# A change to a kernel

A Trainium2 kernel in raw Bass. Each change is traced through the code before it is run; then its result is given, and at the end why.

## The kernel

This version passes the check below. Parts that the changes do not touch are left out, as marked.

~~~python
import math
from contextlib import ExitStack
import numpy as np
import concourse.bass as bass
from concourse import mybir
F32 = mybir.dt.float32
F32R = mybir.dt.float32r
BF16 = mybir.dt.bfloat16
ALU = mybir.AluOpType
ACT = mybir.ActivationFunctionType
AX = mybir.AxisListType.X
BATCH, SEQ, DIM, HEADS, EXPERTS = 8, 512, 512, 16, 8
P = 128
HEAD_DIM = DIM // HEADS
TILES = SEQ // P
GROUPS = DIM // P
PER = P // HEAD_DIM
NG = BATCH * GROUPS
SLOTS = TILES * PER
NS = NG * SLOTS
# ... lines 21 to 29 left out
SELF_MAX = (0, 1, 5)
CROSS_MAX, CROSS_MAX_FIRST = (1, 0), (0, 1, 7)
SELF_LEAD, CROSS_LEAD = 24, 22
def split_slot(n):
    return n // SLOTS, n // PER % TILES, n % PER
def rows_of(j):
    return slice(HEAD_DIM * j, HEAD_DIM * j + HEAD_DIM)
def tile_of(k):
    return slice(P * k, P * k + P)
# ... lines 39 to 45 left out
        self.nc, self.at, self.end = nc, start, end
# ... lines 47 to 51 left out
class Shared:
    def __init__(self, nc, ctx):
        sb = Place(nc, CONSTANTS, OPERANDS)
        self.bank = [ctx.enter_context(nc.psum_tensor(f"bank{i}", [P, 512], F32)) for i in range(8)]
# ... lines 56 to 60 left out
        self.memory_done = ctx.enter_context(nc.semaphore("memory_done"))
# ... lines 62 to 110 left out
class SelfPhase:
    def __init__(self, nc, ctx, t):
        def sem(name):
            return ctx.enter_context(nc.semaphore(name))
# ... lines 115 to 119 left out
        self.raw = [sb(f"raw{i}", [P, SEQ]) for i in range(GROUPS)]
        sb = Place(nc, STAGE, STACKS)
        self.stage = [sb(f"stage{i}", [P, 4, SEQ]) for i in range(2)]
        sb = Place(nc, STACKS, TOP)
        self.memory, self.relu = sb("memory", [P, 2, SEQ]), sb("relu", [P, SEQ])
        self.kq = [sb(f"qk{r}", [P, 2, PER, SEQ], F32R) for r in range(3)]
# ... lines 126 to 128 left out
        self.negmax = [sb(f"self_negmax{i}", [P, PER * TILES]) for i in range(2)]
# ... lines 130 to 135 left out
        self.raw_landed = [sem(f"raw_landed{c}") for c in range(GROUPS)]
        self.kq_landed = [[sem(f"qk_landed{r}_{j}") for j in range(PER)] for r in range(3)]
# ... lines 138 to 141 left out
        self.pe_st, self.pe_mx, self.pe_pv = sem("pe_self_scores_t"), sem("pe_self_scores"), sem("pe_self_pv")
        self.pe_q, self.pe_k, self.pe_k2 = sem("pe_q"), sem("pe_k"), sem("pe_k2")
        self.pe_tot, self.pe_t1, self.pe_t2 = sem("pe_self_total"), sem("pe_self_sums_t"), sem("pe_self_inverse_t")
        self.pe_sh = sem("pe_self_negmax_t")
        self.act_exp, self.act_copied = sem("act_self_exp"), sem("act_self_copied")
        self.act_q, self.act_k, self.act_k2 = sem("act_q"), sem("act_k"), sem("act_k2")
        self.act_tot, self.act_raw, self.act_sh = sem("act_self_total"), sem("act_self_raw"), sem("act_self_shift")
        self.dve_max, self.dve_sh = sem("dve_self_max"), sem("dve_self_shift")
        self.pool_mask, self.pool_add, self.pool_ones = sem("pool_self_mask"), sem("pool_self_add"), sem("pool_qk_ones")
        self.dve_xt, self.dve_w, self.dve_bias = sem("dve_xt"), sem("dve_w"), sem("dve_bias")
        self.dve_k = sem("dve_k")
        self.dve_q, self.dve_norm = sem("dve_q"), sem("dve_self_norm")
SELF_SLOTS = range(-3 * SLOTS, NS + SLOTS)
ROUND_AT = {NS - 2: -1, NS: 0, NS + 7: 1, NS + 12: 2}
PRELUDE, LOADS = NS - 35, NS - 19
# ... lines 157 to 159 left out
def self_tensor(pe, s, second, third, cw, sh):
    pe.wait_ge(sh.const, CONSTS)
    pe.wait_ge(s.pool_ones, 3)
    for n in SELF_SLOTS:
# ... lines 164 to 166 left out
        if 0 <= n < NS:
            first = kt * P
            q0 = min(first, SEQ - 256)
            kq, bank = s.kq[g % 3], sh.bank[2 + n % 2]
# ... lines 171 to 202 left out
        if kt == 2 and j == 1 and 0 <= g + 1 < NG:
            d, n16 = g + 1, PER * TILES
# ... lines 205 to 218 left out
def self_scores(pe, s, sh, m):
    g, j, qt = split_slot(m)
    kq, bank = s.kq[g % 3], sh.bank[SELF_MAX[m % 3]]
# ... lines 222 to 226 left out
    pe.matmul(bank[:, 0:max(keys, 256)], kq[0:96, 0, j, tile_of(qt)], kq[0:96, 1, j, 0:max(keys, 256)],
              start=True, stop=True).then_inc(s.pe_mx, 1)
def self_weighted(pe, s, sh, step):
    g, kt = divmod(step, TILES)
    first, pt = kt * P, s.pt[step % 3]
# ... lines 232 to 240 left out
def self_project(pe, s, sh, g, i):
    b, h = divmod(g, GROUPS)
    which, c = divmod(i, GROUPS)
    bank = sh.bank[6 if which == K else 7]
    col = which * DIM + h * P
    if c == 0:
# ... lines 247 to 253 left out
        elif which == K2:
            pe.wait_ge(s.dve_q, 2 * g + 2)
# ... lines 256 to 264 left out
    if c == GROUPS - 1:
        done.then_inc((s.pe_q, s.pe_k, s.pe_k2)[which], 1)
def self_scalar(act, s, second, third, sh):
    act.wait_ge(s.dve_bias, 2)
    for n in SELF_SLOTS:
# ... lines 270 to 290 left out
        if kt == 1 and j == 1 and 0 <= g - 1 < NG:
# ... lines 292 to 294 left out
            act.activation(s.total[:, :], sh.bank[6][:, :], ACT.Copy).then_inc(s.act_tot, 1)
        if kt == 1 and j == 2 and 0 <= g - 1 < NG:
# ... lines 297 to 299 left out
            act.activation(s.y_raw[:, :], sh.bank[4][:, :], ACT.Copy).then_inc(s.act_raw, 1)
        if kt == 2 and j == 0 and 0 <= g < NG:
# ... lines 302 to 304 left out
            act.activation(s.added[:, :, 0:P], s.pt[TILES * g % 3][:, :, 0:P], ACT.Copy).then_inc(s.act_copied, 1)
        if kt == 1 and j == 3 and 0 <= g + 2 < NG:
# ... lines 307 to 313 left out
            act.activation(ka, ka, ACT.Copy, bias=1.0).then_inc(s.act_k2, 1)
        if kt == 2 and j == 1 and 0 <= g - 1 < NG:
            act.wait_ge(s.dve_norm, 2 * (g - 1) + 1)
            act.activation(s.total[:, :].rearrange("p (a r) -> p a r", r=HEAD_DIM),
                           s.inverse[:, :].unsqueeze(2).to_broadcast([P, TILES * PER, HEAD_DIM]),
                           ACT.Copy).then_inc(s.act_tot, 1)
        if kt == 2 and j == 2 and 0 <= g + 1 < NG:
            d = g + 1
            act.wait_ge(s.pe_sh, d + 1)
            if d >= 1:
                act.wait_ge(s.shift_landed[(d - 1) % 3], 32 * ((d - 1) // 3 + 1))
            act.activation(s.shift[:, 0, :].bitcast(F32R), sh.bank[6][0:PER * TILES, 0:P],
                           ACT.Copy).then_inc(s.act_sh, 1)
        if kt == 3 and j == 1 and 0 <= g + 3 < NG:
            d = g + 3
            if d >= 2:
                for jj in range(PER):
                    act.wait_ge(s.kq_landed[(d - 2) % 3][jj], 48 * ((d - 2) // 3 + 1))
            act.wait_ge(s.pe_q, d + 1)
            act.activation(s.stage[d % 2][:, 0, :].bitcast(F32R), sh.bank[7][:, :], ACT.Identity,
                           bias=bias_column(s, Q, d)).then_inc(s.act_q, 1)
            if d >= 1:
                act.wait_ge(s.dve_q, 2 * d)
            act.activation(s.relu[:, :], sh.bank[7][:, :], ACT.Relu, bias=s.bias_relu[:, d % GROUPS:d % GROUPS + 1],
                           scale=-RELU).then_inc(s.act_q, 1)
# ... lines 339 to 342 left out
def self_vector(dve, s, second, third, cw, sh):
# ... lines 344 to 351 left out
    for i in range(3 * GROUPS):
        which, c = divmod(i, GROUPS)
        hi, lo = (w[:, c, which * DIM:which * DIM + DIM] for w in (s.w_hi, s.w_lo))
        dve.wait_ge(s.raw_landed[c], 16 * (which + 2))
        dve.tensor_copy(hi, s.raw[c][:, :]).then_inc(s.dve_w, 1)
        dve.wait_ge(s.dve_w, 2 * i + 1)
        dve.tensor_tensor(lo, s.raw[c][:, :], hi.bitcast(F32), ALU.subtract).then_inc(s.dve_w, 1)
    for n in SELF_SLOTS:
# ... lines 360 to 363 left out
        if 0 <= m < NS:
            gm, jm, qt = split_slot(m)
            if jm == 0 and qt == 0 and gm >= 2:
                dve.wait_ge(s.pe_sh, gm - 1)
            dve.wait_ge(s.pe_mx, m + 1)
            col = jm * TILES + qt
            scores = sh.bank[SELF_MAX[m % 3]][:, 0:P * (qt + 1)]
            dve.tensor_tensor_reduce(out=scores, in0=scores, in1=sh.future[:, SEQ - P * (qt + 1):SEQ], scale=-1.0,
                                     scalar=-NEG, op0=ALU.add, op1=ALU.min,
                                     accum_out=s.negmax[gm % 2][:, col:col + 1]).then_inc(s.dve_max, 1)
# ... lines 374 to 399 left out
        if kt == 3 and j == 2 and 0 <= g + 3 < NG:
            d = g + 3
            st = s.stage[d % 2]
            dve.wait_ge(s.act_q, 2 * d + 2)
            dve.scalar_tensor_tensor(out=st[:, 1, :].bitcast(F32R), in0=sh.bank[7][:, :], scalar=bias_column(s, Q, d),
                                     in1=st[:, 0, :], op0=ALU.add, op1=ALU.subtract).then_inc(s.dve_q, 1)
            if d >= 1:
                dve.wait_ge(s.memory_stored, 16 * d)
            dve.scalar_tensor_tensor(out=s.memory[:, 0, :], in0=sh.bank[7][:, :], scalar=bias_column(s, Q, d),
                                     in1=s.relu[:, :], op0=ALU.add, op1=ALU.subtract).then_inc(s.dve_q, 1)
# ... lines 410 to 412 left out
def self_split_x(dve, s, x):
    b, c = divmod(x, GROUPS)
    hi, lo = s.xt_hi[b % 2][:, c, :], s.xt_lo[b % 2][:, c, :]
    dve.wait_ge(s.raw_landed[c], 16 * (1 if b == 0 else b + 4))
    if b >= 2:
        dve.wait_ge(s.pe_k2, GROUPS * (b - 1))
    dve.tensor_copy(hi, s.raw[c][:, :]).then_inc(s.dve_xt, 1)
    dve.wait_ge(s.dve_xt, 2 * x + 1)
    dve.tensor_tensor(lo, s.raw[c][:, :], hi.bitcast(F32), ALU.subtract).then_inc(s.dve_xt, 1)
def self_gpsimd(pool, s, second, cw, sh):
    pool.wait_ge(sh.const, CONSTS)
    ones_rows(pool, s.kq, s.pool_ones)
    pool.memset(s.memory[:, 1, 0:1], 0.0).then_inc(s.pool_ones, 1)
# ... lines 426 to 439 left out
        first = kt * P
# ... lines 441 to 451 left out
def self_sync(sp, s, second, third, cw, sh):
    t = s.t
    for c in range(GROUPS):
        sp.dma_start(s.raw[c][:, :], t["x_t"][0, tile_of(c), :]).then_inc(s.raw_landed[c], 16)
    sp.dma_start(s.bias[:, 0:2 * GROUPS], t["b_attn"]).then_inc(s.bias_landed, 16)
    sp.dma_start(s.bias[:, 2 * GROUPS:], t["b_k2"]).then_inc(s.bias_landed, 16)
    for i in range(3 * GROUPS):
# ... lines 459 to 464 left out
        sp.dma_start(s.raw[c][:, :], src).then_inc(s.raw_landed[c], 16)
    for g in range(2):
        self_load_v(sp, s, g)
    for n in SELF_SLOTS:
# ... lines 469 to 471 left out
        if kt == 0 and j == 0 and GROUPS <= g + 7 < NG:
# ... lines 473 to 478 left out
            sp.dma_start(s.raw[c][:, :], t["x_t"][b, tile_of(c), :]).then_inc(s.raw_landed[c], 16)
        if kt == 1 and j == 1 and 0 <= g + 2 < NG:
            d = g + 2
            sp.wait_ge(s.dve_k, d + 1)
            sp.wait_ge(s.dve_q, 2 * d + 1)
            if d >= 3:
                sp.wait_ge(s.pe_st, SLOTS * (d - 2))
# ... lines 486 to 489 left out
        if kt == 2 and j == 3 and 0 <= g + 2 < NG:
            d = g + 2
            sp.wait_ge(s.act_k2, 2 * d + 2)
            sp.wait_ge(s.dve_q, 2 * d + 2)
            if d == 0:
                sp.wait_ge(s.pool_ones, 4)
            sp.dma_start(t["memory"][d // GROUPS, d % GROUPS][:, 0:2, :], s.memory[:, :, :]).then_inc(s.memory_stored, 16)
        if kt == 3 and j == 0 and 0 <= g + 1 < NG:
# ... lines 498 to 500 left out
            if d >= 3:
                sp.wait_ge(s.pe_st, SLOTS * (d - 2))
            store_shift(sp, s.kq[d % 3], s.shift, s.shift_landed[d % 3])
        if kt == 3 and j == 3 and 0 <= g - 1 < NG:
            d = g - 1
            sp.wait_ge(s.dve_norm, 2 * d + 2)
# ... lines 507 to 513 stand in the diff
    arrive(sp, sh.self_done)
def self_load_v(sp, s, g):
    b, h = divmod(g, GROUPS)
    src = s.t["x"][b].rearrange("(k p) d -> p k d", p=P)[:, :, tile_of(h)]
    sp.dma_start(s.v[g % 2][:, :, :], src).then_inc(s.v_landed[g % 2], 16)
def load_stack(sp, tile, stage, landed, heads=range(PER)):
    for j in heads:
        for band, operands in enumerate(BANDS):
            sp.dma_start(tile[rows_of(band), :, j, :].bitcast(F32), stage[rows_of(j), operands, :]).then_inc(landed[j], 16)
# ... lines 523 to 526 left out
class CrossWeights:
    def __init__(self, nc, sb, ctx):
        def sem(name):
            return ctx.enter_context(nc.semaphore(name))
# ... lines 531 to 536 left out
        self.small_landed, self.pe_fold, self.dve_fold = sem("c_small_landed"), sem("pe_fold"), sem("dve_fold")
        self.dve_small, self.pool_zero = sem("dve_small"), sem("pool_fold_zero")
class MemoryPhase:
    def __init__(self, nc, sb, ctx, t):
        def sem(name):
            return ctx.enter_context(nc.semaphore(name))
        self.t = t
        self.wp_hi, self.wp_lo = sb("wproj_hi", [P, GROUPS, DIM], F32R), sb("wproj_lo", [P, GROUPS, DIM], F32R)
        self.bproj = sb("bproj", [P, DIM])
        self.past, self.own = sb("past", [P, P]), sb("own_head", [P, P])
        self.ln = Norm(nc, sb, sem, "ln1")
        early = Place(nc, sb.at, STAGE)
        self.fold = early("fold", [P, 3, P])
        odd = [sb(f"y_{part}1", [P, GROUPS, SEQ], F32R) for part in ("hi", "lo")]
        self.y_ar = [sb(f"my_ar{i}", [P, ZERO + 1 + SEQ]) for i in range(3)]
        self.ending = sb.at
        self.ma = [sb(f"ma{r}", [P, 2, SEQ]) for r in range(3)]
        self.e = [sb(f"e{i}", [P, TILES, P]) for i in range(2)]
        self.kat = [sb(f"ka_t{i}", [P, TILES - 1, P]) for i in range(2)]
# ... lines 556 to 562 stand in the diff
        self.mt = [sb(f"mt{i}", [P, PER, TILES, P]) for i in range(2)]
        self.state = [sb(f"state{i}", [P, TILES - 1, P]) for i in range(2)]
        self.even = sb.at
# ... lines 566 to 568 left out
        self.fold_landed, self.raw_landed = sem("fold_landed"), [sem(f"mraw_landed{i}") for i in range(2)]
        self.ma_landed = [sem(f"ma_landed{r}") for r in range(3)]
        self.x_landed, self.x1_stored = [sem(f"mx_landed{i}") for i in range(3)], [sem(f"x1_stored{i}") for i in range(3)]
        self.pe_ms, self.pe_p, self.pe_pv = sem("pe_ms"), sem("pe_m_state"), sem("pe_m_pv")
        self.pe_yt, self.pe_kt, self.act_kt, self.dve_e = sem("pe_yt"), sem("pe_ka_t"), sem("act_ka_t"), sem("dve_e")
# ... lines 574 to 576 left out
        self.pe_po, self.dve_po, self.pool_x = sem("pe_m_proj"), sem("dve_m_proj"), sem("pool_m_x")
        self.pool_const, self.dve_wp = sem("pool_m_const"), sem("dve_wp")
SCALE_MEMORY = 0.5 * LEAK * SCALE_SELF
MEMORY_ROUNDS = range(-1, NG + GROUPS + 3)
SPLITS, FOLDS = (0, 1), (3, 4)
# ... lines 582 to 590 stand in the diff
STACK_HEADS = ((0,), (1, 2), (3,))
def slots_behind(i):
    return range(*SLOTS_BEHIND.get(i, (0, 0)))
def prepared(i, part):
    d, at = divmod(i - PREPARE, PREPARE_ROUNDS)
    return d if 0 <= d < 3 and at == part else None
def memory_tensor(pe, first, s, third, cw, sh):
# ... lines 598 to 602 left out
    arrive(pe, sh.memory_done)
def memory_round_tensor(pe, first, s, third, cw, sh, i):
    d = prepared(i, QUERY)
    if 0 <= i < NG:
# ... lines 607 to 612 stand in the diff
    if 0 <= i < NG:
        memory_state(pe, s, sh, i)
# ... lines 615 to 624 stand in the diff
    if i == FOLDS[1]:
# ... lines 626 to 631 stand in the diff
    if g >= 1:
        pe.wait_ge(s.dve_ms, 2 * g)
        pe.wait_ge(s.act_ms, 2 * g)
    else:
        pe.wait_ge(first.dve_max, NS)
        pe.wait_ge(first.act_exp, NS)
    for c in range(TILES):
        for j in range(PER):
            done = pe.matmul(sh.bank[j][:, tile_of(c)], ma[rows_of(j), 1, tile_of(c)], ma[rows_of(j), 0, tile_of(c)],
                             start=True, stop=True)
    done.then_inc(s.pe_ms, 1)
def memory_state(pe, s, sh, g):
    pe.wait_ge(s.act_kt, g + 1)
    pe.wait_ge(s.dve_e, g + 1)
    for c in range(TILES - 1):
        done = pe.matmul(sh.bank[7][:, tile_of(c)], s.kat[g % 2][:, c, :], s.e[g % 2][:, c, :], start=True, stop=True)
# ... lines 648 to 665 left out
def memory_transposed(pe, first, s, sh, g):
    pe.wait_ge(s.ma_landed[g % 3], 32 * (g // 3 + 1))
    if g >= 1:
        pe.wait_ge(s.dve_e, g)
    else:
        pe.wait_ge(first.dve_max, NS)
    for k in range(TILES):
        late = slice(ZERO + P * k, ZERO + P * k + P)
        done = pe.transpose(sh.bank[5][:, tile_of(k)], s.y_ar[g % 3][:, late], sh.ident[:, :])
# ... lines 675 to 679 left out
    for c in range(TILES - 1):
        done = pe.transpose(sh.bank[7][:, tile_of(c)], s.ma[g % 3][:, 1, tile_of(c)], sh.ident[:, :])
    done.then_inc(s.pe_kt, 1)
def memory_fold(pe, first, s, cw, sh, c):
    if c == 0:
        pe.wait_ge(s.fold_landed, 16 * 13)
# ... lines 686 to 693 stand in the diff
        pe.wait_ge(s.act_y, GROUPS * (b + 1))
        pe.wait_ge(s.dve_y, 2 * GROUPS * (b + 1))
    if t == 0:
        pe.wait_ge(s.dve_wp, 2 * GROUPS)
        pe.wait_ge(cw.dve_fold, GROUPS + 1)
    else:
        pe.wait_ge(s.dve_po, t)
    for c in range(GROUPS):
        done = triple(pe, sh.bank[6][:, :], (s.y_hi[b % 2][:, c, tile_of(k)], s.y_lo[b % 2][:, c, tile_of(k)]),
                      (s.wp_hi[:, c, :], s.wp_lo[:, c, :]), c == 0, c == GROUPS - 1)
# ... lines 704 to 711 left out
def memory_round_scalar(act, s, third, sh, i):
# ... lines 713 to 715 left out
    d = prepared(i, QUERY)
    if 0 <= i < NG:
# ... lines 718 to 720 left out
        for j in (2, 3):
            act.activation(s.mt[i % 2][:, j, :, :], sh.bank[j][:, :].rearrange("p (c q) -> p c q", q=P), ACT.Copy,
                           scale=SCALE_MEMORY).then_inc(s.act_ms, 1)
    if d is not None:
        cross_x1t_copy(act, third, sh, d)
    if 0 <= i - 1 < NG:
        g = i - 1
        b, h = divmod(g, GROUPS)
        act.wait_ge(s.dve_y, 2 * g + 1)
# ... lines 730 to 737 stand in the diff
        if g >= 2:
# ... lines 739 to 744 stand in the diff
            s.ln.apply(act, b, kk, s.x[b % 3][:, kk, :], s.x[b % 3][:, kk, :])
def memory_vector(dve, s, third, cw, sh):
# ... lines 747 to 751 left out
    arrive(dve, sh.memory_done)
def memory_round_vector(dve, s, third, cw, sh, i):
    if 0 <= i < NG:
# ... lines 755 to 757 left out
            dve.wait_ge(s.pe_pv, i - 1)
        dve.wait_ge(s.pe_ms, i + 1)
# ... lines 760 to 765 stand in the diff
        if i >= 2:
            dve.wait_ge(s.pe_pv, i - 1)
        dve.tensor_tensor(s.state[i % 2][:, :, :], sh.bank[7][:, 0:P * (TILES - 1)].rearrange("p (c d) -> p c d", d=P),
                          s.own[:, :].unsqueeze(1).to_broadcast([P, TILES - 1, P]), ALU.mult).then_inc(s.dve_s, 1)
    if 0 <= i - 1 < NG:
        g = i - 1
        dve.wait_ge(s.pe_pv, g + 1)
        if g >= 1:
# ... lines 774 to 782 stand in the diff
        b, h = divmod(g, GROUPS)
        if h == 0:
# ... lines 785 to 787 left out
        dve.tensor_tensor(s.e[g % 2][:, :, :], s.x[b % 3][:, :, tile_of(h)],
                          sh.bank[5][:, :].rearrange("p (k d) -> p k d", d=P), ALU.subtract).then_inc(s.dve_e, 1)
    if 0 <= i - 1 < NG:
        g = i - 1
        b, h = divmod(g, GROUPS)
# ... lines 793 to 801 stand in the diff
    if i == FOLDS[1]:
        dve.wait_ge(cw.pe_fold, GROUPS + 1)
        dve.tensor_copy(cw.a[:, :], sh.bank[6][:, 0:P]).then_inc(cw.dve_fold, 1)
    if i == SMALL + 3:
        memory_small_weights(dve, s, cw)
    t = i - BEHIND
    if 0 <= t < BATCH * TILES:
        b, k = divmod(t, TILES)
# ... lines 810 to 812 left out
        dve.tensor_tensor(x, sh.bank[6][:, :], x, ALU.add).then_inc(s.dve_po, 1)
        dve.wait_ge(s.dve_po, t + 1)
        s.ln.statistics(dve, b, k, x)
def memory_folded(dve, cw, sh, c):
    dve.wait_ge(cw.pe_fold, c + 1)
# ... lines 818 to 828 left out
def memory_split(dve, raw, landed, times, hi, lo, done, i):
    dve.wait_ge(landed, 16 * times)
    dve.tensor_copy(hi, raw[:, :]).then_inc(done, 1)
    dve.wait_ge(done, 2 * i + 1)
    dve.tensor_tensor(lo, raw[:, :], hi.bitcast(F32), ALU.subtract).then_inc(done, 1)
def memory_constants(pool, s, cw, part):
    if part == 0:
        for y in s.y_ar:
            pool.memset(y[:, ZERO:ZERO + 1], 0.0).then_inc(s.pool_const, 1)
        pool.memset(s.fold[:, :, :], 0.0).then_inc(cw.pool_zero, 1)
    if part == 2:
        pool.memset(cw.row_ones[:, :].bitcast(F32), 1.0).then_inc(cw.pool_zero, 1)
# ... lines 841 to 848 left out
    if part == 5:
        for j in range(PER):
            pool.wait_ge(s.pool_const, 6 + j)
            pool.memset(s.own[rows_of(j), rows_of(j)], SCALE_MEMORY).then_inc(s.pool_const, 1)
        pool.wait_ge(s.pool_const, MEMORY_CONSTS)
def memory_gpsimd(pool, s, third, cw, sh):
    for i in MEMORY_ROUNDS:
# ... lines 856 to 867 left out
        if i == 3:
            pool.wait_ge(s.fold_landed, 16 * 13)
            pool.tensor_scalar(s.bproj[:, :], s.bproj[:, :], 2.0, None, ALU.mult).then_inc(s.pool_const, 1)
# ... lines 871 to 873 left out
        if 0 <= t < BATCH * TILES:
            b, k = divmod(t, TILES)
            x = s.x[b % 3][:, k, :]
            pool.wait_ge(s.dve_e, GROUPS * (b + 1))
            pool.tensor_tensor(x, x, s.bproj[:, :], ALU.add).then_inc(s.pool_x, 1)
        b, k = divmod(i - BEHIND - TILES + 1, TILES)
        if k == 0 and 0 <= b < BATCH:
            s.ln.factors(pool, b)
        if i == SMALL - 1:
            pool.wait_ge(sh.self_done, 5)
            pool.memset(s.rows_raw[:, :, :], 0.0).then_inc(cw.pool_zero, 1)
        d = prepared(i, SPLIT)
        if d is not None:
            cross_key_low(pool, third, d)
        if i == PREPARE - 2:
            pool.wait_ge(s.pool_x, t + 1)
            cross_constants(pool, third, cw)
# ... lines 891 to 897 stand in the diff
        sp.wait_ge(first.pe_k2, NG)
        sp.wait_ge(first.memory_stored, 16 * NG)
# ... lines 900 to 915 stand in the diff
        sp.dma_start(s.rows_raw[row:row + 1, i, :], src).then_inc(cw.small_landed, 16)
def memory_sync(sp, s, third, cw, sh):
    for i in MEMORY_ROUNDS:
        if i not in ROUND_AT.values():
            memory_round_sync(sp, s, third, cw, sh, i)
        for n in slots_behind(i):
# ... lines 922 to 949 stand in the diff
        memory_load_bias(sp, s, cw, 1)
    if i == SMALL + 1:
        memory_load_bias(sp, s, cw, 2)
        sp.dma_start(cw.gate_raw[:, :, :], t["gate_w"].rearrange("(c p) n -> p c n", p=P)).then_inc(cw.small_landed, 16)
    d = prepared(i, LOAD)
    if d is not None:
# ... lines 956 to 958 left out
        cross_load_keys(sp, third, d)
    for part, heads in enumerate(STACK_HEADS):
# ... lines 961 to 976 stand in the diff
        sp.wait_ge(s.pe_pv, g - 2)
    sp.dma_start(s.ma[g % 3][:, :, :], s.t["memory"][b, h][:, 0:2, :]).then_inc(s.ma_landed[g % 3], 16)
    if g >= 3:
        sp.wait_ge(s.dve_y, 2 * (g - 3) + 1)
    sp.dma_start(s.y_ar[g % 3][:, ZERO + 1:], s.t["y_ar"][b, tile_of(h), :]).then_inc(s.ma_landed[g % 3], 16)
def memory_load_x(sp, s, b):
    sp.dma_start(s.x[b % 3][:, :, :], s.t["x"][b].rearrange("(k p) d -> p k d", p=P)).then_inc(s.x_landed[b % 3], 16)
class CrossPhase:
    def __init__(self, nc, ctx, t, second, weights_end):
        def sem(name):
            return ctx.enter_context(nc.semaphore(name))
        self.t = t
        sb = Place(nc, ATTENTION, TOP)
        self.kq = [sb(f"cqk{r}", [P, 2, PER, SEQ], F32R) for r in range(3)]
        self.stage = sb("cstage", [P, 4, SEQ])
        self.x1g = [sb(f"x1_group{i}", [P, TILES, P]) for i in range(3)]
        self.x1t = sb("x1t", [P, SEQ])
        self.negmax = [sb(f"cross_negmax{i}", [P, PER * TILES]) for i in range(2)]
# ... lines 995 to 1018 left out
        self.kq_landed = [sem(f"cqk_landed{r}") for r in range(3)]
# ... lines 1020 to 1023 left out
        self.pe_st, self.pe_mx, self.pe_pv = sem("pe_cross_scores_t"), sem("pe_cross_scores"), sem("pe_cross_pv")
        self.pe_x1t, self.pe_q, self.pe_sh = sem("pe_x1t"), sem("pe_cross_q"), sem("pe_cross_negmax_t")
        self.pe_tot = sem("pe_cross_total")
        self.act_exp, self.act_x1t, self.act_k, self.act_q = sem("act_cross_exp"), sem("act_x1t"), sem("act_ck"), sem("act_cq")
        self.act_raw, self.act_sh = sem("act_cross_raw"), sem("act_cross_shift")
        self.dve_max, self.dve_q, self.dve_sh = sem("dve_cross_max"), sem("dve_cq"), sem("dve_cross_shift")
        self.pool_k, self.pool_add, self.pool_ones = sem("pool_ck"), sem("pool_cross_add"), sem("pool_cqk_ones")
        self.dve_norm = sem("dve_cross_norm")
        self.pe_po, self.pe_x2t, self.pe_gate, self.pe_lt = sem("pe_po"), sem("pe_x2t"), sem("pe_gate"), sem("pe_logits")
        self.pe_ex, self.dve_po, self.dve_x2t, self.act_x2t = sem("pe_ex"), sem("dve_po"), sem("dve_x2t"), sem("act_x2t")
# ... lines 1034 to 1037 left out
def behind(n):
    b, r = divmod(n, BATCH_SLOTS)
    return [(bb, r + more) for bb, more in ((b - 1, 0), (b - 2, BATCH_SLOTS)) if 0 <= bb < BATCH]
PROJECT, APPLY, TRANSPOSE, GATE, LOGITS, EXPERT = 12, 31, 35, 39, 44, 48
# ... lines 1042 to 1051 stand in the diff
def cross_slot_tensor(pe, second, s, cw, sh, n):
    g, kt, j = split_slot(n)
    if 0 <= n < NS:
        kq = s.kq[g % 3]
# ... lines 1056 to 1061 left out
        pe.matmul(sh.bank[2 + n % 2][:, :], kq[0:98, 1, j, tile_of(kt)], kq[0:98, 0, j, :],
                  start=True, stop=True).then_inc(s.pe_st, 1)
    for b, slot in behind(n):
# ... lines 1065 to 1086 stand in the diff
    for b, slot in behind(n):
        cross_expert(pe, s, cw, sh, b, slot, 1)
def cross_weighted(pe, second, s, sh, step):
    g, kt = divmod(step, TILES)
# ... lines 1091 to 1097 left out
    for j in range(PER):
        done = pe.matmul(sh.bank[4][rows_of(j), :], s.v[g % 2][:, kt, rows_of(j)], s.pt[step % 3][:, j, :],
                         start=(kt == 0), stop=(kt == TILES - 1), skip_group_check=True)
    done.then_inc(s.pe_pv, 1)
def cross_x1t(pe, s, sh, d):
    pe.wait_ge(s.x1g_landed[d % 3], 16 * (d // 3 + 1))
# ... lines 1104 to 1119 stand in the diff
        else:
            pe.wait_ge(s.dve_sh, min(g + 1, NG))
            pe.wait_ge(s.dve_norm, (TILES + 1) * (g - 1))
        pe.wait_ge(s.pool_add, 3 * g)
        for jj in range(PER):
            done = pe.matmul(bank[rows_of(jj), :], sh.ones[:, :], s.added[:, jj, :], start=True, stop=True,
                             skip_group_check=True)
# ... lines 1127 to 1133 stand in the diff
            pe.wait_ge(s.dve_q, g + 3)
        pe.transpose(bank[0:n16, 0:P], s.negmax[d % 2][:, :], sh.ident[:, :]).then_inc(s.pe_sh, 1)
def cross_bias(pe, cw, bank, i):
    pe.matmul(bank[:, :], cw.row_ones[:, :], cw.rows[:, i, :], start=True, stop=False)
def cross_batch(pe, second, s, cw, sh, b, slot):
    if PROJECT <= slot < PROJECT + TILES * GROUPS:
        k, c = divmod(slot - PROJECT, GROUPS)
        bank = sh.bank[6 + k % 2]
        if c == 0:
            if k < 2:
                if b >= 1:
                    pe.wait_ge(s.dve_u, UNITS * b - 1 + k)
                else:
                    pe.wait_ge(second.dve_po, BATCH * TILES)
                    pe.wait_ge(second.dve_s, NG)
                    pe.wait_ge(cw.dve_small, 4)
            else:
                pe.wait_ge(s.dve_po, TILES * b + k - 1)
# ... lines 1152 to 1156 left out
    if TRANSPOSE <= slot < TRANSPOSE + GROUPS:
# ... lines 1158 to 1160 left out
        if c < 2:
            pe.wait_ge(s.dve_po, TILES * b + 3 + c)
# ... lines 1163 to 1181 left out
def cross_expert(pe, s, cw, sh, b, slot, half):
    if not EXPERT <= slot < EXPERT + UNITS * UNIT_SLOTS:
        return
    u, third = divmod(slot - EXPERT, UNIT_SLOTS)
    k, i = divmod(u, 2)
    bank = sh.bank[6 + u % 2]
# ... lines 1188 to 1197 left out
    for part in range(4 * third + 2 * half, 4 * third + 2 * half + 2):
        c, which = divmod(part, 3)
        x = s.x2t_lo if which == 1 else s.x2t_hi
        w = s.e_lo if which == 2 else s.e_hi
        done = pe.matmul(bank[:, :], x[:, c, tile_of(k)], w[:, i, c, :], start=False, stop=(part == 11))
    if third == UNIT_SLOTS - 1 and half == 1:
# ... lines 1204 to 1207 left out
def cross_x1t_copy(act, s, sh, d):
    act.wait_ge(s.pe_x1t, d + 1)
# ... lines 1210 to 1218 stand in the diff
def cross_slot_scalar(act, second, s, sh, n):
    g, kt, j = split_slot(n)
    at = n % SLOTS
# ... lines 1222 to 1228 stand in the diff
            act.wait_ge(s.dve_norm, (TILES + 1) * (g - 1))
        act.activation(s.y_raw[:, :], sh.bank[4][:, :], ACT.Copy).then_inc(s.act_raw, 1)
    if at == 12 and 0 <= g + 1 < NG:
        e = g + 1
        act.wait_ge(s.pe_sh, e + 1)
        if e >= 2:
            act.wait_ge(s.shift_landed[(e - 2) % 3], 32 * ((e - 2) // 3 + 1))
        act.activation(s.shift[e % 2][:, 0, :].bitcast(F32R), sh.bank[5][0:PER * TILES, 0:P],
                       ACT.Copy).then_inc(s.act_sh, 1)
    if at == 13 and 3 <= g + 3 < NG:
        cross_key_high(act, s, g + 3)
    if n in SPLIT_EXPERT:
        i = SPLIT_EXPERT.index(n)
        w, c = divmod(i, GROUPS)
        if i == 0:
            act.wait_ge(sh.memory_done, 4)
            act.wait_ge(second.x1_stored[0], 16 * 3)
            act.wait_ge(second.x1_stored[1], 16 * 3)
        act.wait_ge(s.weight_landed[c % 2], 16 * (i // 2 + 1))
        act.activation(s.e_hi[:, w, c, :], s.tanh[c % 2][:, :], ACT.Copy).then_inc(s.act_exp_hi, 1)
    for b, slot in behind(n):
        cross_batch_scalar(act, s, sh, b, slot)
    if 0 <= n < NS:
# ... lines 1252 to 1256 left out
        if n == 0:
            act.wait_ge(second.pe_pv, NG)
            act.wait_ge(second.x1_stored[2], 16 * 2)
# ... lines 1260 to 1262 left out
def cross_batch_scalar(act, s, sh, b, slot):
# ... lines 1264 to 1268 left out
    if TRANSPOSE + 1 <= slot < TRANSPOSE + 1 + GROUPS:
# ... lines 1270 to 1273 left out
        act.activation(s.x2t_hi[:, c, :], sh.bank[6 + c % 2][:, :], ACT.Copy).then_inc(s.act_x2t, 1)
    if slot == LOGITS - 1:
# ... lines 1276 to 1278 left out
        act.activation(s.lt[:, :], sh.bank[6][0:EXPERTS, :], ACT.Copy).then_inc(s.act_lt, 1)
# ... lines 1280 to 1288 left out
    if r == 2 and 0 <= u < UNITS:
        k, i = divmod(u, 2)
        act.wait_ge(s.dve_u, UNITS * b + u + 1)
        act.wait_ge(s.dve_gate, GATE_OPS * (b + 1))
        act.activation(s.tanh[i][:, :], s.tanh[i][:, :], ACT.Copy, scale=s.w[i][:, k:k + 1]).then_inc(s.act_w, 1)
# ... lines 1294 to 1300 left out
    n = 2 * TILES * EXPERTS
    return sh.bank[7][:, n + TILES * i:n + TILES * i + TILES]
# ... lines 1303 to 1325 stand in the diff
            dve.wait_ge(s.pe_po, TILES * ((e - 1) // GROUPS))
        dve.tensor_tensor(s.y[:, e % (GROUPS + 1), :], sh.bank[5][:, :], s.y_raw[:, :], ALU.mult).then_inc(s.dve_norm, 1)
    if at == 13 and 0 <= g + 1 < NG:
# ... lines 1329 to 1331 left out
        dve.tensor_tensor(hl[:, 1, :].bitcast(F32R), sh.bank[5][0:PER * TILES, 0:P], hl[:, 0, :],
                          ALU.subtract).then_inc(s.dve_sh, 1)
# ... lines 1334 to 1347 stand in the diff
        if k == 0:
            dve.wait_ge(s.x1_landed, 16 * (b + 1))
        dve.wait_ge(s.pe_po, TILES * b + k + 1)
        dve.tensor_tensor(s.x1[:, k, :], sh.bank[6 + k % 2][:, :], s.x1[:, k, :], ALU.add).then_inc(s.dve_po, 1)
    if 0 <= k < TILES and r == 1:
        dve.wait_ge(s.dve_po, TILES * b + k + 1)
# ... lines 1354 to 1373 left out
def cross_gate_first(dve, s, sh, b):
# ... lines 1375 to 1379 left out
    dve.reduce_max(s.g_max[:, :], logits, AX).then_inc(s.dve_gate, 1)
    dve.tensor_copy(s.lg[:, :, :], logits).then_inc(s.dve_gate, 1)
    dve.reduce_max(s.g_rest[:, :], logits[:, :, 1:EXPERTS], AX).then_inc(s.dve_gate, 1)
# ... lines 1383 to 1386 left out
    second = s.lg[:, :, 1]
# ... lines 1388 to 1394 left out
    dve.reduce_sum(gate_column(sh, 0), s.gb[:, :, :], AX).then_inc(s.dve_gate, 1)
    dve.wait_ge(s.dve_gate, n + 8)
    dve.tensor_scalar(s.keep[1][:, :], gate_column(sh, 0), 1.0, None, ALU.is_equal).then_inc(s.dve_gate, 1)
def cross_gate_weights(dve, s, sh, b):
# ... lines 1399 to 1401 left out
    dve.reduce_sum(s.g_rest[:, :], powers, AX).then_inc(s.dve_gate, 1)
# ... lines 1403 to 1462 left out
def cross_sync(sp, second, s, sh):
    for n in CROSS_SLOTS:
        cross_slot_sync(sp, second, s, sh, n)
    sp.wait_ge(s.out_stored, 16 * BATCH)
def cross_slot_sync(sp, second, s, sh, n):
    t = s.t
    g = n // SLOTS
    at = n % SLOTS
    if n == 0:
        sp.wait_ge(second.pe_pv, NG)
        sp.wait_ge(second.x1_stored[2], 16 * 2)
        for d in range(2):
            cross_load_v(sp, s, d)
    if n == CROSS_SLOTS[0]:
        sp.wait_ge(sh.memory_done, 4)
# ... lines 1478 to 1493 left out
    if at == 13 and 0 <= g + 1 < NG:
# ... lines 1495 to 1497 left out
        if e >= 3:
            sp.wait_ge(s.pe_st, SLOTS * (e - 2))
        store_shift(sp, s.kq[e % 3], s.shift[e % 2], s.shift_landed[e % 3])
    for b, slot in behind(n):
        if slot == 1:
            if b >= 1:
                sp.wait_ge(s.ln2.applied, TILES * b)
            else:
                sp.wait_ge(sh.memory_done, 4)
            sp.wait_ge(second.x1_stored[b % 3], 16 * (b // 3 + 1))
# ... lines 1508 to 1511 left out
def cross_load_stack(sp, s, d, heads=range(PER)):
    sp.wait_ge(s.dve_q, d + 1)
    sp.wait_ge(s.pool_k, d + 1)
    if d >= 3:
        sp.wait_ge(s.pe_st, SLOTS * (d - 2))
    load_stack(sp, s.kq[d % 3], s.stage, [s.kq_landed[d % 3]] * PER, heads)
def cross_load_keys(sp, s, d):
    b, h = divmod(d, GROUPS)
    if d >= 1:
        sp.wait_ge(s.kq_landed[(d - 1) % 3], 48 * PER * ((d - 1) // 3 + 1))
    sp.dma_start(s.stage[:, 3, :], s.t["ctx_t"][b, tile_of(h), :]).then_inc(s.keys_landed, 16)
def cross_load_expert(sp, s, i):
    w, c = divmod(i, GROUPS)
    sp.dma_start(s.tanh[c % 2][:, :], s.t[f"w{w}_t"][tile_of(c), :]).then_inc(s.weight_landed[c % 2], 16)
def cross_load_x1_group(sp, second, s, g):
    b, h = divmod(g, GROUPS)
    sp.wait_ge(second.x1_stored[b % 3], 16 * (b // 3 + 1))
# ... lines 1529 to 1538 left out
        sh = Shared(nc, sems)
        first = SelfPhase(nc, sems, t)
        place = Place(nc, OPERANDS, STAGE)
        cw = CrossWeights(nc, place, sems)
        weights_end = place.at
        second = MemoryPhase(nc, place, sems, t)
        third = CrossPhase(nc, sems, t, second, weights_end)
# ... lines 1546 to 1603 left out
~~~

## The check

Each version is built for the chip and then run in the instruction-level simulator with its race detector on. The run must end, and the outputs must be finite and agree with the reference within bounds. A version can fail by a data race, a semaphore race, a deadlock, NaN or inf, wrong values, a read of memory that it has not written, or a refusal by the build. The simulator fills memory that was never written with NaN and refuses most reads of bytes that still belong to an earlier tile. The race detector takes semaphore waits and drains, with what follows from them, as order. Queue order serves between TensorE's matmuls and transposes, except in the row-tile case below; on another engine it does not order a compute instruction's write after an earlier compute instruction's read, whatever the distance. It also counts as data races, when nothing orders them, two engines on one PSUM bank and 32-partition quadrant, reads included; two matmuls from different row tiles of one tiling mode into one bank and quadrant; and two Pool instructions in which different Q7 cores both read or both write the same 16 partitions, the cores being counted from each operand's start partition. A wait on an engine's compute instruction covers its earlier compute instructions. Most reads of SBUF or PSUM bytes last written under another tensor's name are refused, padding included.

## Change 1, to the kernel above

~~~diff
--- before.py
+++ after.py
@@ -507,7 +507,7 @@
             sp.dma_start(t["y_ar"][d // GROUPS, tile_of(d % GROUPS), :], s.y_ar[d % 2][:, :],
                          ).then_inc(s.y_stored[d % 2], 16)
         if n >= LOADS:
-            memory_prelude_sync(sp, s, second, n - LOADS)
+            memory_prelude_sync(sp, s, second, cw, n - LOADS)
     for i in range(2):
         sp.wait_ge(s.y_stored[i], 16 * (NG // 2))
     sp.wait_ge(s.pe_mx, NS)
@@ -556,7 +556,7 @@
         self.y_sum = sb("y_sum", [P, SEQ])
         raw = Place(nc, sb.at, STAGE)
         third = sb("mx2", [P, TILES, DIM])
-        self.raw = [raw(f"mraw{i}", [P, SEQ]) for i in range(2)]
+        self.raw = [raw(f"mraw{i}", [P, SEQ]) for i in range(GROUPS)]
         sb = Place(nc, STAGE, STACKS)
         self.x = [sb("mx0", [P, TILES, DIM]), sb("mx1", [P, TILES, DIM]), third]
         sb = Place(nc, STACKS, ATTENTION)
@@ -582,9 +582,10 @@
 SMALL = 5
 BEHIND = GROUPS + 1
 MEMORY_CONSTS, MEMORY_CONST_PARTS = 10, 6
+EARLY_MAX = (19, 21, 22, 23, 24, 25, 27, 28, 29, 30, 31)
 LAST = NG - 1
-SLOTS_BEHIND = {LAST: (-22, -18), LAST + 1: (-18, -14), LAST + 2: (-14, -9), LAST + 3: (-9, -4), LAST + 4: (-4, 0),
-                LAST + 5: (0, 2), LAST + 6: (2, 5), LAST + 7: (5, 8)}
+SLOTS_BEHIND = {LAST: (-16, 0), LAST + 1: (0, 2), LAST + 2: (2, 6), LAST + 3: (6, 10), LAST + 4: (10, 14),
+                LAST + 5: (14, 18), LAST + 6: (18, 22), LAST + 7: (22, 25)}
 CROSS_SLOTS = range(SLOTS_BEHIND[LAST + 7][1], NS + 2 * BATCH_SLOTS)
 PREPARE, PREPARE_ROUNDS = 12, 6
 LOAD, SPLIT, QUERY, STACK = range(4)
@@ -607,6 +608,12 @@
         memory_scores(pe, first, s, sh, i)
     if i in FOLDS:
         memory_fold(pe, first, s, cw, sh, 2 * FOLDS.index(i))
+    if i in EARLY_MAX:
+        m = 2 * EARLY_MAX.index(i)
+        pe.wait_ge(s.dve_po, i - BEHIND)
+        cross_max(pe, third, sh, m)
+        pe.wait_ge(s.dve_e, i + 1)
+        cross_max(pe, third, sh, m + 1)
     if d is not None:
         pe.wait_ge(s.dve_e, i + 1)
         cross_x1t(pe, third, sh, d)
@@ -615,10 +622,11 @@
     if 0 <= i - 1 < NG:
         memory_weighted(pe, first, s, sh, i - 1)
     if d is not None:
-        cross_query(pe, third, cw, sh, d)
+        pe.wait_ge(s.dve_po, i - BEHIND)
+        cross_query(pe, third, cw, sh, 6, d)
     if 0 <= i + 1 < NG:
-        if d is not None:
-            pe.wait_ge(third.dve_q, d + 1)
+        if i in EARLY_MAX:
+            pe.wait_ge(third.dve_max, 2 * EARLY_MAX.index(i) + 2)
         memory_transposed(pe, first, s, sh, i + 1)
     if i in FOLDS:
         memory_fold(pe, first, s, cw, sh, 2 * FOLDS.index(i) + 1)
@@ -626,6 +634,10 @@
         pe.wait_ge(cw.dve_fold, GROUPS)
         pe.matmul(sh.bank[6][:, 0:P], s.fold[:, 0, :], s.fold[:, 1, :], start=True, stop=True).then_inc(cw.pe_fold, 1)
     if 0 <= i - BEHIND < BATCH * TILES:
+        if i in EARLY_MAX:
+            pe.wait_ge(third.dve_max, 2 * EARLY_MAX.index(i) + 1)
+        if d is not None:
+            pe.wait_ge(third.dve_q, d + 1)
         memory_project(pe, s, cw, sh, i - BEHIND)
 def memory_scores(pe, first, s, sh, g):
     ma = s.ma[g % 3]
@@ -686,8 +698,8 @@
         pe.wait_ge(first.dve_norm, 2 * NG)
     else:
         pe.wait_ge(cw.dve_fold, c)
-    pe.wait_ge(s.raw_landed[c % 2], 16 * (2 + c // 2 + 1))
-    pe.matmul(sh.bank[6][:, :], s.fold[:, 2, :], s.raw[c % 2][:, :], start=True, stop=True).then_inc(cw.pe_fold, 1)
+    pe.wait_ge(s.raw_landed[c % 2], 16 * 4)
+    pe.matmul(sh.bank[6][:, :], s.fold[:, 2, :], s.raw[c][:, :], start=True, stop=True).then_inc(cw.pe_fold, 1)
 def memory_project(pe, s, cw, sh, t):
     b, k = divmod(t, TILES)
     if k == 0:
@@ -730,8 +742,6 @@
         if h == 0 and b >= 2:
             act.wait_ge(s.pe_po, TILES * (b - 1))
         act.activation(s.y_hi[b % 2][:, h, :], s.y_sum[:, :], ACT.Copy).then_inc(s.act_y, 1)
-    if d is not None:
-        cross_query_high(act, third, sh, d)
     if 0 <= i + 1 < NG:
         g = i + 1
         act.wait_ge(s.pe_kt, g + 1)
@@ -739,6 +749,8 @@
             act.wait_ge(s.pe_p, g - 1)
         act.activation(s.kat[g % 2][:, :, :], sh.bank[7][:, 0:P * (TILES - 1)].rearrange("p (c d) -> p c d", d=P),
                        ACT.Copy).then_inc(s.act_kt, 1)
+    if d is not None:
+        cross_query_high(act, third, sh, 6, d)
     b, k = divmod(i - BEHIND - TILES, TILES)
     if k == 0 and 0 <= b < BATCH:
         for kk in range(TILES):
@@ -760,6 +772,9 @@
         for j in (0, 1):
             dve.tensor_tensor(s.mt[i % 2][:, j, :, :], sh.bank[j][:, :].rearrange("p (c q) -> p c q", q=P),
                               s.past[:, :].unsqueeze(1).to_broadcast([P, TILES, P]), ALU.mult).then_inc(s.dve_ms, 1)
+        if i in EARLY_MAX:
+            for m in (2 * EARLY_MAX.index(i), 2 * EARLY_MAX.index(i) + 1):
+                cross_max_taken(dve, third, sh, m)
         if i in FOLDS:
             memory_folded(dve, cw, sh, 2 * FOLDS.index(i))
         dve.wait_ge(s.pe_p, i + 1)
@@ -774,9 +789,6 @@
             dve.wait_ge(s.act_y, g)
             dve.wait_ge(s.dve_y, 2 * g)
         dve.tensor_tensor(s.y_sum[:, :], sh.bank[4][:, :], s.y_ar[g % 3][:, ZERO + 1:], ALU.add).then_inc(s.dve_y, 1)
-    d = prepared(i, QUERY)
-    if d is not None:
-        cross_query_low(dve, third, sh, d)
     if 0 <= i + 1 < NG:
         g = i + 1
         dve.wait_ge(s.pe_yt, g + 1)
@@ -793,9 +805,12 @@
         dve.wait_ge(s.act_y, g + 1)
         dve.tensor_tensor(s.y_lo[b % 2][:, h, :], s.y_sum[:, :], s.y_hi[b % 2][:, h, :].bitcast(F32),
                           ALU.subtract).then_inc(s.dve_y, 1)
+    d = prepared(i, QUERY)
+    if d is not None:
+        cross_query_low(dve, third, sh, 6, d)
     if i in SPLITS:
         for c in (2 * SPLITS.index(i), 2 * SPLITS.index(i) + 1):
-            memory_split(dve, s.raw[c % 2], s.raw_landed[c % 2], c // 2 + 1, s.wp_hi[:, c, :], s.wp_lo[:, c, :],
+            memory_split(dve, s.raw[c], s.raw_landed[c % 2], 2, s.wp_hi[:, c, :], s.wp_lo[:, c, :],
                          s.dve_wp, c)
     if i in FOLDS:
         memory_folded(dve, cw, sh, 2 * FOLDS.index(i) + 1)
@@ -891,7 +906,7 @@
         for n in slots_behind(i):
             cross_slot_gpsimd(pool, third, n)
     arrive(pool, sh.memory_done)
-def memory_prelude_sync(sp, first, s, at):
+def memory_prelude_sync(sp, first, s, cw, at):
     t = s.t
     if at == 0:
         sp.wait_ge(first.pe_mx, NS)
@@ -900,16 +915,19 @@
         for i in range(2):
             sp.wait_ge(first.y_stored[i], 16 * 4)
         sp.wait_ge(s.pool_const, 3)
+        sp.wait_ge(cw.pool_zero, 1)
         memory_load(sp, s, 0)
         memory_load_x(sp, s, 0)
-    if at in (1, 3):
-        memory_load(sp, s, at // 2 + 1)
-    if at == 2:
-        for c in range(2):
-            sp.dma_start(s.raw[c][:, :], t["w_proj_t"][tile_of(c), :]).then_inc(s.raw_landed[c], 16)
-def memory_load_fold(sp, s, i, heads):
-    for j in heads:
-        sp.dma_start(s.fold[rows_of(j), i, rows_of(j)], s.t[("wq", "wk", "wv")[i]]).then_inc(s.fold_landed, 16)
+    if at in (1, 2):
+        memory_load(sp, s, at)
+        for c in (2 * at - 2, 2 * at - 1):
+            sp.dma_start(s.raw[c][:, :], t["w_proj_t"][tile_of(c), :]).then_inc(s.raw_landed[c % 2], 16)
+    if 3 <= at < 9:
+        i, half = 2 - (at - 3) // 2, (at - 3) % 2
+        for j in (2 * half, 2 * half + 1):
+            sp.dma_start(s.fold[rows_of(j), i, rows_of(j)], t[("wq", "wk", "wv")[i]]).then_inc(s.fold_landed, 16)
+    if at == 9:
+        sp.dma_start(s.bproj[:, :], t["b_proj"].partition_broadcast(P)).then_inc(s.fold_landed, 16)
 def memory_load_bias(sp, s, cw, i):
     for row in (0, 32):
         src = s.t[("bo", "b0", "b1")[i]].partition_broadcast(1)
@@ -922,28 +940,18 @@
             cross_slot_sync(sp, s, third, sh, n)
 def memory_round_sync(sp, s, third, cw, sh, i):
     t = s.t
-    if i == 0:
-        for c in range(2, GROUPS):
-            sp.wait_ge(s.dve_wp, 2 * (c - 2) + 2)
-            sp.dma_start(s.raw[c % 2][:, :], t["w_proj_t"][tile_of(c), :]).then_inc(s.raw_landed[c % 2], 16)
     if 1 <= i and i + 2 < NG:
         memory_load(sp, s, i + 2)
+    if i in (1, 2):
+        for c in (2 * i - 2, 2 * i - 1):
+            sp.wait_ge(s.dve_wp, 2 * c + 2)
+            sp.dma_start(s.raw[c][:, :], t["wo_t"][tile_of(c), :]).then_inc(s.raw_landed[c % 2], 16)
     if i == 1:
-        sp.wait_ge(cw.pool_zero, 1)
-        memory_load_fold(sp, s, 2, range(PER))
-        memory_load_fold(sp, s, 0, range(2))
         memory_load_x(sp, s, 1)
-    if i == 2:
-        for c in range(2):
-            sp.wait_ge(s.dve_wp, 2 * (c + 2) + 2)
-            sp.dma_start(s.raw[c % 2][:, :], t["wo_t"][tile_of(c), :]).then_inc(s.raw_landed[c % 2], 16)
-        memory_load_fold(sp, s, 0, range(2, PER))
-        memory_load_fold(sp, s, 1, range(PER))
-        sp.dma_start(s.bproj[:, :], t["b_proj"].partition_broadcast(P)).then_inc(s.fold_landed, 16)
-    if i == 3:
-        for c in range(2, GROUPS):
-            sp.wait_ge(cw.pe_fold, c - 1)
-            sp.dma_start(s.raw[c % 2][:, :], t["wo_t"][tile_of(c), :]).then_inc(s.raw_landed[c % 2], 16)
+    b, k = divmod(i - BEHIND - TILES, TILES)
+    if k == 1 and 0 <= b < BATCH - 3:
+        sp.wait_ge(s.x1_stored[b % 3], 16 * (b // 3 + 1))
+        memory_load_x(sp, s, b + 3)
     if i == SMALL:
         sp.wait_ge(cw.pool_zero, 3)
         memory_load_bias(sp, s, cw, 0)
@@ -961,16 +969,12 @@
         d = prepared(i, STACK + part)
         if d is not None:
             cross_load_stack(sp, third, d, heads)
-    b, k = divmod(i - BEHIND - TILES, TILES)
+    if i == SMALL:
+        sp.wait_ge(cw.pe_fold, GROUPS)
+        memory_load_x(sp, s, 2)
     if k == 0 and 0 <= b < BATCH:
         sp.wait_ge(s.ln.applied, TILES * (b + 1))
         sp.dma_start(t["x1"][b].rearrange("(k p) d -> p k d", p=P), s.x[b % 3][:, :, :]).then_inc(s.x1_stored[b % 3], 16)
-    if i == SMALL:
-        sp.wait_ge(cw.pe_fold, GROUPS)
-        memory_load_x(sp, s, 2)
-    if k == 1 and 0 <= b < BATCH - 3:
-        sp.wait_ge(s.x1_stored[b % 3], 16 * (b // 3 + 1))
-        memory_load_x(sp, s, b + 3)
 def memory_load(sp, s, g):
     b, h = divmod(g, GROUPS)
     if g >= 3:
@@ -1042,10 +1046,28 @@
 STATS3, FACTORS3, APPLY3, STORE = 62, 81, 83, 87
 UNITS, UNIT_SLOTS = 2 * TILES, 3
 GATE_FIRST, GATE_OPS = 9, 15
-SPLIT_EXPERT = tuple(range(13, 13 + 12 * 2 * GROUPS, 12))
-THREE_BANKS = 4 * SLOTS
+SPLIT_EXPERT = tuple(range(29, 29 + 10 * 2 * GROUPS, 10))
+SLOT_MAX, THREE_BANKS = 2 * len(EARLY_MAX), 4 * SLOTS
 def max_bank(sh, m):
+    if m < SLOT_MAX:
+        return sh.bank[6 - m % 2]
     return sh.bank[CROSS_MAX_FIRST[m % 3] if m < THREE_BANKS else CROSS_MAX[m % 2]]
+def cross_max(pe, s, sh, m):
+    gm, jm, qt = split_slot(m)
+    kq = s.kq[gm % 3]
+    if jm == 0 and qt == 0:
+        if gm == 0:
+            pe.wait_ge(s.pool_ones, 3)
+        pe.wait_ge(s.kq_landed[gm % 3], 48 * PER * (gm // 3 + 1))
+    pe.matmul(max_bank(sh, m)[:, :], kq[0:96, 0, jm, tile_of(qt)], kq[0:96, 1, jm, :],
+              start=True, stop=True).then_inc(s.pe_mx, 1)
+def cross_max_taken(dve, s, sh, m):
+    gm, jm, qt = split_slot(m)
+    if jm == 0 and qt == 0 and gm >= 2:
+        dve.wait_ge(s.pe_sh, gm - 1)
+    dve.wait_ge(s.pe_mx, m + 1)
+    col = jm * TILES + qt
+    dve.reduce_max(s.negmax[gm % 2][:, col:col + 1], max_bank(sh, m)[:, :], AX, negate=True).then_inc(s.dve_max, 1)
 def cross_tensor(pe, second, s, cw, sh):
     for n in CROSS_SLOTS:
         cross_slot_tensor(pe, second, s, cw, sh, n)
@@ -1065,22 +1087,15 @@
         cross_batch(pe, second, s, cw, sh, b, slot)
         cross_expert(pe, s, cw, sh, b, slot, 0)
     m = n + CROSS_LEAD
-    if 0 <= m < NS:
-        gm, jm, qt = split_slot(m)
-        kq = s.kq[gm % 3]
-        if jm == 0 and qt == 0:
-            if gm == 0:
-                pe.wait_ge(s.pool_ones, 3)
-            pe.wait_ge(s.kq_landed[gm % 3], 48 * PER * (gm // 3 + 1))
+    if SLOT_MAX <= m < NS:
         if m >= THREE_BANKS:
             pe.wait_ge(s.dve_max, m - 1)
-        elif m >= 3:
+        elif m >= SLOT_MAX + 3:
             pe.wait_ge(s.dve_max, m - 2)
         else:
             pe.wait_ge(second.dve_ms, 2 * NG)
             pe.wait_ge(second.dve_s, NG)
-        pe.matmul(max_bank(sh, m)[:, :], kq[0:96, 0, jm, tile_of(qt)], kq[0:96, 1, jm, :],
-                  start=True, stop=True).then_inc(s.pe_mx, 1)
+        cross_max(pe, s, sh, m)
     if j == 0 and 0 <= n // PER - 2 < NG * TILES:
         cross_weighted(pe, second, s, sh, n // PER - 2)
     cross_group(pe, s, cw, sh, g, n % SLOTS)
@@ -1104,16 +1119,16 @@
     for k in range(TILES):
         done = pe.transpose(sh.bank[5][:, tile_of(k)], s.x1g[d % 3][:, k, :], sh.ident[:, :])
     done.then_inc(s.pe_x1t, 1)
-def cross_query(pe, s, cw, sh, d):
+def cross_query(pe, s, cw, sh, bank, d):
     pe.wait_ge(s.act_x1t, d + 1)
-    pe.matmul(sh.bank[5][:, :], cw.a[:, :], s.x1t[:, :], start=True, stop=True).then_inc(s.pe_q, 1)
+    pe.matmul(sh.bank[bank][:, :], cw.a[:, :], s.x1t[:, :], start=True, stop=True).then_inc(s.pe_q, 1)
 def cross_group(pe, s, cw, sh, g, at):
     bank = sh.bank[5]
     if at == 14 and 3 <= g + 3 < NG:
         pe.wait_ge(s.dve_sh, g + 2)
         cross_x1t(pe, s, sh, g + 3)
     if at == 0 and 3 <= g + 2 < NG:
-        cross_query(pe, s, cw, sh, g + 2)
+        cross_query(pe, s, cw, sh, 5, g + 2)
     if at == 4 and 0 <= g - 1 < NG:
         if g + 2 < NG:
             pe.wait_ge(s.dve_q, g + 3)
@@ -1127,7 +1142,7 @@
         done.then_inc(s.pe_tot, 1)
     if at == 11 and 0 <= g + 1 < NG:
         d, n16 = g + 1, PER * TILES
-        pe.wait_ge(s.dve_max, n16 * (d + 1))
+        pe.wait_ge(s.dve_max, max(n16 * (d + 1), SLOT_MAX))
         if g >= 1:
             pe.wait_ge(s.dve_norm, (TILES + 1) * g)
         else:
@@ -1210,9 +1225,9 @@
     if d >= 1:
         act.wait_ge(s.pe_q, d)
     act.activation(s.x1t[:, :], sh.bank[5][:, :], ACT.Copy).then_inc(s.act_x1t, 1)
-def cross_query_high(act, s, sh, d):
+def cross_query_high(act, s, sh, bank, d):
     act.wait_ge(s.pe_q, d + 1)
-    act.activation(s.stage[:, 0, :].bitcast(F32R), sh.bank[5][:, :], ACT.Copy).then_inc(s.act_q, 1)
+    act.activation(s.stage[:, 0, :].bitcast(F32R), sh.bank[bank][:, :], ACT.Copy).then_inc(s.act_q, 1)
 def cross_key_high(act, s, d):
     act.wait_ge(s.keys_landed, 16 * (d + 1))
     act.activation(s.stage[:, 2, :].bitcast(F32R), s.stage[:, 3, :], ACT.Copy).then_inc(s.act_k, 1)
@@ -1222,7 +1237,7 @@
     if at == 15 and 3 <= g + 3 < NG:
         cross_x1t_copy(act, s, sh, g + 3)
     if at == 1 and 3 <= g + 2 < NG:
-        cross_query_high(act, s, sh, g + 2)
+        cross_query_high(act, s, sh, 5, g + 2)
     if at == 5 and 0 <= g - 1 < NG:
         act.wait_ge(s.pe_pv, TILES * g)
         if g >= 2:
@@ -1303,23 +1318,21 @@
 def cross_vector(dve, s, sh):
     for n in CROSS_SLOTS:
         cross_slot_vector(dve, s, sh, n)
-def cross_query_low(dve, s, sh, d):
+def cross_query_low(dve, s, sh, bank, d):
     dve.wait_ge(s.act_q, d + 1)
-    dve.tensor_tensor(s.stage[:, 1, :].bitcast(F32R), sh.bank[5][:, :], s.stage[:, 0, :],
+    dve.tensor_tensor(s.stage[:, 1, :].bitcast(F32R), sh.bank[bank][:, :], s.stage[:, 0, :],
                       ALU.subtract).then_inc(s.dve_q, 1)
 def cross_slot_vector(dve, s, sh, n):
     g = n // SLOTS
     at = n % SLOTS
     if at == 2 and 3 <= g + 2 < NG:
-        cross_query_low(dve, s, sh, g + 2)
+        cross_query_low(dve, s, sh, 5, g + 2)
     if 5 <= at < 5 + TILES and 0 <= g - 1 < NG:
         sums = sh.bank[5][:, tile_of(at - 5)]
         dve.wait_ge(s.pe_tot, g)
         dve.reciprocal(sums, sums).then_inc(s.dve_norm, 1)
     if at == 9 and 0 <= g - 1 < NG:
         e = g - 1
-        if e == 0:
-            dve.wait_ge(sh.memory_done, 4)
         dve.wait_ge(s.dve_norm, (TILES + 1) * e + TILES)
         dve.wait_ge(s.act_raw, e + 1)
         if e > GROUPS:
@@ -1334,14 +1347,8 @@
     for b, slot in behind(n):
         cross_batch_vector(dve, s, sh, b, slot)
     m = n + CROSS_LEAD
-    if 0 <= m < NS:
-        gm, jm, qt = split_slot(m)
-        if jm == 0 and qt == 0 and gm >= 2:
-            dve.wait_ge(s.pe_sh, gm - 1)
-        dve.wait_ge(s.pe_mx, m + 1)
-        col = jm * TILES + qt
-        dve.reduce_max(s.negmax[gm % 2][:, col:col + 1], max_bank(sh, m)[:, :], AX,
-                       negate=True).then_inc(s.dve_max, 1)
+    if SLOT_MAX <= m < NS:
+        cross_max_taken(dve, s, sh, m)
 def cross_batch_vector(dve, s, sh, b, slot):
     k, r = divmod(slot - PROJECT - GROUPS, GROUPS)
     if 0 <= k < TILES and r == 0:
~~~

### Trace

1. Hunks, in order.
   - `memory_prelude_sync` gains `cw`.
   - `mraw` grows from 2 to 4 tiles of 2 KiB.
   - New `EARLY_MAX` (11 rounds). `SLOTS_BEHIND` now runs -16..25.
   - PE round: two `cross_max` (banks 6, 5), query moved to bank 6, waits moved.
   - `memory_fold` uses `raw[c]` with a count of 64.
   - ACT: `cross_query_high` placed after `kat`.
   - DVE: `cross_max_taken` added; `cross_query_low` moved later; splits wait for 32.
   - Prelude: loads of w_proj, fold and bproj.
   - `memory_round_sync`: wo loads in rounds 1 and 2, x loads reordered.
   - `SPLIT_EXPERT` starts at 29 with step 10.
   - Helpers extracted. The `memory_done` wait in the DVE is removed.

2. Space. `raw = Place(nc, sb.at, STAGE)` starts where `mx2` starts. `mx2` is 4*512*4 = 8192 B and four `mraw` are 4*2048 = 8192 B, so they end together and no limit moves.

3. Counts on `raw_landed`. The prelude at=1 loads c=0,1 and at=2 loads c=2,3. `raw_landed[0]` gets tiles 0 and 2, reaching 32. DVE split c=0 in round 0 waits for 32, so both must have landed in full. The wo load of c=0 waits `dve_wp` 2, which comes after that wait, so its increments cannot meet the 32. Round 1 reloads c=0,1 (`dve_wp` 2, 4), round 2 reloads c=2,3 (6, 8). The fold waits 64, all four DMAs. The Trainium skill's DMA page warns that two DMAs sharing a semaphore make an intermediate count meaningless; here the first wait on each semaphore and the fold's wait are for the sum of everything issued. The raw tiles are replaced by x(2) at i=5 after `pe_fold` 4, which covers rounds 3 and 4.

4. Fold and bproj. at=3..8 issues 6*2 = 12 loads, at=9 one more: 13, matching `16 * 13`. The index i goes 2,2,1,1,0,0, with heads 0,1 then 2,3. The pool's zeroing of `fold` is closed by `sp.wait_ge(cw.pool_zero, 1)` at at=0. `at` reaches NS+15-(NS-19) = 34, so all parts run. Are the bytes free at NS-18? at=0 waits `pe_k2` NG and `memory_stored` 16*NG; the exact tenants of that place are left out. `ma` and `y_ar`, in the same place, are loaded at that point as well.

5. i=1: `memory_load(3)` waits `pe_pv` 1 and `dve_y` 1, both round 1. i=2 waits `dve_wp` 8, DVE's round 1, which needs only loads already issued: ma, `y_ar`, x and w_proj. No cycle. The x(b+3) load at k==1 (i=10, 14..26) waits a store issued one round earlier. `b, k` are set before use on the printed lines.

6. Early maxima, bank 6. Round 19: m=0, `max_bank` gives 6. PE waits `dve_po` 14, the read of project t=13 from round 18. DVE takes m, and project t=14 waits `dve_max` 1. Middle, round 25 (index 5): m=10, `dve_po` 20, project waits 11. Last, round 31 (index 10): m=20, `dve_po` 26, project waits 21. Query rounds are 12+6d+2 = 14, 20, 26; none is in `EARLY_MAX`, so bank 6 has one extra guest per round.

7. Bank 5. m odd waits `dve_e` i+1, DVE's read of transpose i. `memory_transposed(i+1)` waits `dve_max` 2*index+2. In round 31 there is no transpose; the next user is slot -5, `max(16, 22)` = 22. Closed.

8. Operands of the early maxima. `kq[0]` lands from rounds 15..17 with 4*3*16 = 192; m=0 at round 19 waits it with `pool_ones` 3. m=16 at round 28 (index 8) waits `kq_landed[1]`, stacks of rounds 21..23. `negmax[0]` takes 0..15, `negmax[1]` 16..21. Matmul and reduce operands are of the kind the old slot code used, SBUF to PSUM and PSUM to SBUF.

9. Could the early waits deadlock? DVE's round i does `mt`, then both maxima, before `pe_p`. PE issued scores and both maxima before the state matmul. Their conditions, `dve_po` i-5 and `dve_e` i+1, come from round i-1. No cycle.

10. Query move. The removed wait on `dve_q` before the transpose protected bank 5; now bank 5 holds only x1t, and `cross_query` waits `act_x1t` d+1 earlier on PE. Bank 6: the query waits `dve_po`; ACT reads, DVE waits `act_q` then reads, project waits `dve_q` d+1. ACT's `kat` before the query needs `pe_kt`, issued by PE before the project, so the order is acyclic.

11. Slot ranges. -16..0, 0..2, 2..6, 6..10, 10..14, 14..18, 18..22, 22..25 join without gaps. m = n+22 = 22 at n=0 picks up after SLOT_MAX 22. m=22,23,24 use banks 1,7,0 after `dve_ms` 64 and `dve_s` 32; m=25 waits `dve_max` 23, m=22 in the same bank. m=64 switches as before. m=31 comes at n=9, before the transpose at n=11 needing 32.

12. Slots inside memory rounds that wait for `memory_done` would hang. SP waits it at `CROSS_SLOTS[0]` = 25, ACT at n=29 (formerly 13), both after round 38. The printed waits are safe. Hidden gpsimd and PE lines are not judged.

13. Earlier overlap. n=0 moves from round 36 to 32. SP and ACT wait `pe_pv` NG and `x1_stored[2]` 32 (store of b=5 at i=29). Question: does a cross tile lie on `y_sum`, which DVE and ACT still use in round 32? From n=2 on, PE has passed project t=28, which waits `act_y` 32 and `dve_y` 64, so `pe_st` orders later exponentials. Among the exponentials only n=0,1 lack it, and the v loads lack it too; their addresses are in left-out lines 995 to 1018. Left open.

14. `y_raw` at n=21 lost the earlier ACT `memory_done`. It waits `pe_pv` 4, issued at PE n=20 in round 37, after the last project of round 36, so anything PE read is covered. DVE's `y` at n=25 lost its wait, but has `pe_tot` 1 (PE n=20) and `act_raw` 1 (ACT n=21, round 37, where the last `ln.apply` runs). If the tiles lie on projection operands or norm data, these close it; addresses are left out.

15. Experts. Splits now run 29..99; first expert use is at slot 48 of b=0, n = 64+48 = 112, so the high halves are done in time. `cross_batch` starts at n=76, clear of the memory rounds' bank 6.

16. Weighing. No printed line gives a fault. The riskiest new access is the early maximum in banks 5 and 6, closed by `pe.wait_ge(third.dve_max, 2 * EARLY_MAX.index(i) + 2)` and its +1 twin before the project, and for the last one in bank 5 by the 22 at slot -5. The remaining doubt is a data race through unseen overlays, from cross slots running four rounds earlier and from the dropped `memory_done`. The forecast is a pass, with a data race as the likeliest alternative.

Verdict before the run: it passes the check (chance of passing: 67 in 100).

### Result

The version passed the check. It also gave the right result on a Trainium2 chip.

## Why change 1 passed

A near version failed with a data race:

~~~text
PsumBankConflict: PSUM bank conflict (core 0): PE WRITE(bank5) and the earlier DVE READ(bank5) both use PSUM bank 5, partitions 0-31, and nothing orders them: the earlier instruction is DVE instruction #1613 and engine PE is only synchronized with DVE instructions through #1612.
Prior Instruction I-19474 : DVE TensorReduce wait:S[pe_cross_scores]>=22 out=[dt.float32@cross_negmax1_139_set+5:[[16, 128], [1, 1]]] in=[dt.float32@bank5_set:[[512, 128], [1, 512]]] op=AluOpType.max axis=AxisListType.X negate=True  update:S[dve_cross_max]++1
[cut]
~~~

From that version to this one:

~~~diff
--- before.py
+++ after.py
@@ -1143,5 +1143,5 @@
     if at == 11 and 0 <= g + 1 < NG:
         d, n16 = g + 1, PER * TILES
-        pe.wait_ge(s.dve_max, n16 * (d + 1))
+        pe.wait_ge(s.dve_max, max(n16 * (d + 1), SLOT_MAX))
         if g >= 1:
             pe.wait_ge(s.dve_norm, (TILES + 1) * g)
~~~

Bank 5 in round 31 is the likeliest place to break. The last early maximum is `m=21`; `6 - m % 2` puts it in bank 5, and the DVE reduces it into `negmax[1]`, column 21 - 16 = 5.

In the earlier `EARLY_MAX` rounds PE waits `2 * EARLY_MAX.index(i) + 2` before `memory_transposed` reuses bank 5. That wait sits under `if 0 <= i + 1 < NG`, which is false at i = 31. PE then waits only 2*10+1 = 21 before `memory_project`, so it knows `m=20` is taken, not `m=21`.

The next printed PE write to bank 5 is the transpose of slot -5 (`at == 11`, g = -1, d = 0) into `bank[0:n16, 0:P]`, partitions 0-15. The old count is 16*1 = 16; `max(n16 * (d + 1), SLOT_MAX)` makes it 22.

The near version's message fits: the read waits `pe_cross_scores` 22 and writes `negmax1` at +5, and PE is ordered only through the DVE instruction before #1613. The cut message does not name the PE write; it is likely this transpose.

The deciding rule, two engines on one bank and quadrant needing order, is in the message and on the skill's PSUM page.

The trace in hindsight. The forecast was right. Step 7 decided it: it saw that round 31 has no transpose and closed slot -5 with 22, which is the line the near version lacks.

Step 8 has one false number: "m=16 at round 28 (index 8)". `EARLY_MAX[8]` is 29, so m=16 is taken in round 29; the stacks of rounds 21..23 still precede it.

Steps 4, 13 and 14 rested partly on left-out addresses. The pass settles, for the simulator, the open overlap doubt of step 13 and the dropped `memory_done` wait of step 14; which addresses make them safe is not printed.

To carry over. When a change adds guests to a shared PSUM bank over a list of rounds, check the last guest separately: a wait placed under a guard that ends one round sooner does not cover it, and something else must order that guest before the bank's next user, here the count at that user.
